# Four-group cross-attention with query, key, value and output projections plus residual

A Trainium2 kernel in raw Bass, and a series of changes to it. Each change is traced through the code, then its result is given.

`project_context` runs one program per engine that splits inputs and weights into HI and LO parts, multiplies them in three passes, and stores keys and values to DRAM. Its last run also starts attention: the first query products, scores and softmax rows are interleaved with its V tiles and K blocks. `attend` then runs 80 units (16 batches of five 128-channel blocks) through slots of eight steps, in which PE computes scores, ACT exponentiates, DVE takes maxima and sums, Pool subtracts the small groups' maxima, and sync packs and loads. Query products pass through one PSUM buffer, `m_ps`, and one SBUF buffer, `q_out`, while `qpack`, `kpack` and `vt` are small rings. Semaphores, many with counts per unit, pair or block, order most handovers between engines.

## The inputs

The reference program's inputs, by name, type and shape:

~~~text
x: float32 [16, 512, 640]
ctx_2048: float32 [16, 512, 1024]
L0_xattn_to_q_w: float32 [640, 640]
L0_xattn_to_k_w: float32 [1024, 640]
L0_xattn_to_v_w: float32 [1024, 640]
L0_xattn_to_k_object_w: float32 [1024, 640]
L0_xattn_to_v_object_w: float32 [1024, 640]
L0_xattn_to_k_others_w: float32 [1024, 640]
L0_xattn_to_v_others_w: float32 [1024, 640]
L0_xattn_to_k_ip_w: float32 [1024, 640]
L0_xattn_to_v_ip_w: float32 [1024, 640]
L0_xattn_to_out_w: float32 [640, 640]
L0_xattn_to_out_b: float32 [640]
~~~

## The kernel

This version passes the check below. Parts that the changes do not touch are left out, as marked.

~~~python
import math
from collections import namedtuple
from contextlib import ExitStack
import concourse.bass as bass
from concourse import mybir
ALU = mybir.AluOpType
ACT = mybir.ActivationFunctionType
AX_X = mybir.AxisListType.X
F32 = mybir.dt.float32
F32R = mybir.dt.float32r
BATCH = 16
TOK = 512
CH = 640
CTX = 1024
HD = 32
P = 128
QC = CH // P
CC = CTX // P
HPU = P // HD
N_TXT, N_OBJ, N_OTH = 77, 4, 4
SMALL = N_TXT + N_OBJ + N_OTH
REST = P - SMALL
GROUPS = 4
SCALE = float(HD) ** -0.5
HI, LO = 0, 1
PASSES = ((HI, HI), (HI, LO), (LO, HI))
IPN = TOK - SMALL + 1
REST_B = 8
RUN_LIST = ([("txt", 0), ("txt", 1), ("txt", 2), ("txt", 3), ("ip", 0), ("ip", 1), ("rest", 0), ("ip", 2), ("ip", 3),
             ("rest", 1)] + [("ip", b) for b in range(4, BATCH)])
RUNS = len(RUN_LIST)
TXT_BATCHES = ((0, 5), (5, 10), (10, 13), (13, 16))
TXT_ROWS = ((0, 384), (384, 768), (768, 1024), (1024, 1232))
LAST_TXT = 3
S_AFTER = {1: 0, 2: 1, 4: 2, 5: 3}
S_COLS = CH // 2
N_SM = BATCH * N_OBJ
SM = N_OBJ + N_OTH
KR = 5
K_COLS = SM + IPN
def v_tiles(n):
    return [(a, min(P, n - a)) for a in range(0, n, P)]
UNITS = BATCH * QC
QKR = 4
VR = 3
OR = 2
HR = 9
PR = 6
STEPS = 8
QT = TOK // P
KT = TOK // P
PAIRS = HPU * QT // 2
ITEMS = HPU * KT
DUOS = ITEMS // 2
ROWS_S = 3 * HD
TURN = 2 * GROUPS * HPU
ROWS_ST = ROWS_S + 2 * GROUPS
BLOCKS = ((HI, HI), (LO, HI), (HI, LO))
IP = GROUPS - 1
PARTS = ((0, HPU // 2), (HPU // 2, HPU))
PAIRS_UPTO = [2 * to for _, to in PARTS]
PRODUCTS = QC * len(PASSES)
Q_AHEAD = {5: (4, 8), 7: (11, 13)}
Q_BEHIND = {4: (0, 4), 5: (8, 11), 7: (13, 15)}
X_STEPS = {0: (0,), 1: (1,), 2: (2,), 3: (3,), 4: (4,)}
X_EARLY = 3
Y_LAG = 9
Y_AHEAD = {1: (0, 5), 3: (10, 15)}
Y_BEHIND = {1: (5, 10)}
FIRST = 4
LAST = UNITS - QC
LATE = UNITS - 2
Y_LATE = {k: (2 * k, min(2 * k + 2, PRODUCTS)) for k in range(STEPS)}
Attention = namedtuple("Attention", "sync_ops pool_ops pe_ops act_ops dve_ops wq wq_raw xs x_raw s_ps st_ps om_ps "
                                    "from_run_before from_values_weights from_values")
SyncOps = namedtuple("SyncOps", "load_rows pack_queries first_keys first_values rest")
PoolOps = namedtuple("PoolOps", "less_max rest")
PeOps = namedtuple("PeOps", "queries scores rest")
ActOps = namedtuple("ActOps", "rows rest")
DveOps = namedtuple("DveOps", "set_rows keep_queries rows rest")
def attention(nc, d):
    def sem(name):
        return nc.alloc_semaphore(name)
# ... lines 84 to 124 left out
    s_ps = nc.alloc_psum_tensor("s_ps", [P, 2, 2, 512], F32)
    st_ps = nc.alloc_psum_tensor("st_ps", [P, 2, 512], F32)
    om_ps = nc.alloc_psum_tensor("om_ps", [P, 2, 512], F32)
# ... lines 128 to 160 left out
    def unit(u):
        return 0 <= u < UNITS
    def use(u, ring):
        return u // ring + 1
# ... lines 165 to 184 left out
    def sync_ops(sp):
        def block_rows(u):
            return u // QC, slice(u % QC * P, (u % QC + 1) * P)
        def load_x(m, chunks):
            for c in chunks:
                if c < QC - 1:
                    sp.wait_ge(x_read, (m // QC - 1) * (QC - 1) + c + 1)
                else:
                    sp.wait_ge(q_acc, m)
                sp.dma_start(x_raw[:, c, :], d["xT"][m // QC, c * P:(c + 1) * P, :]).then_inc(x_in[c], 16)
        def pack_keys(u):
            r, (b, cols) = u % QKR, block_rows(u)
            if u >= QKR:
                sp.wait_ge(st_done, DUOS * (u - QKR + 1))
            for n, (_, part) in enumerate(BLOCKS):
                sp.dma_start(kpack[r][n * HD:(n + 1) * HD, :, :].bitcast(F32),
                             d["kT"][b, part, cols, :].rearrange("(j c) t -> c j t", c=HD)).then_inc(k_packed[r], 16)
        def pack_queries(u):
            r = u % QKR
            if u >= QKR:
                sp.wait_ge(st_done, DUOS * (u - QKR + 1))
            sp.wait_ge(q_lo, u + 1)
            for n, (part, _) in enumerate(BLOCKS):
                sp.dma_start(qpack[r][n * HD:(n + 1) * HD, :, :].bitcast(F32), q_out[:, part, :].bitcast(F32)).then_inc(q_packed[r], 16)
        def pack_lse(u):
            sp.wait_ge(lse_turned, u + 1)
            for b in range(QT):
                rows = qpack[u % QKR][ROWS_S:ROWS_ST, :, :].bitcast(F32).rearrange("c j (t b i) -> c j t b i", t=QT, b=QT)
                sp.dma_start(rows[:, :, :, b, :], lse_t[b * TURN:(b + 1) * TURN, :].bitcast(F32)
                             .rearrange("c (t i) -> c t i", t=QT)).then_inc(lse_packed[u % QKR], 16)
        def load_values(u):
            r, (b, cols) = u % VR, block_rows(u)
            if u >= VR:
                sp.wait_ge(pv_done, KT * (u - VR + 1))
            row = 0
            for g, n in (("txt", N_TXT), ("obj", N_OBJ), ("oth", N_OTH), ("rest", REST)):
                sp.dma_start(vt[r][row:row + n, 0, :], d[f"v_{g}_rows"][b * n:(b + 1) * n, cols]).then_inc(v_in[r], 16)
                row += n
            sp.dma_start(vt[r][:, 1:KT, :], d["v_ip_rows"][b, :, cols].rearrange("(t p) n -> p t n", p=P))\
                .then_inc(v_in[r], 16)
# ... lines 225 to 240 left out
            pack_keys(1)
            pack_queries(2)
            pack_keys(2)
        def first_values():
            load_values(0)
            load_values(1)
            pack_queries(3)
            pack_lse(0)
        def load_rows():
            sp.dma_start(small_rows, d["group_rows"]).then_inc(rows_in, 16)
        def slot(m):
            if unit(m - Y_LAG) and m - Y_LAG < LAST:
                load_residual(m - Y_LAG)
            if m == UNITS:
                load_last_residuals()
            if unit(m - 1) and m > FIRST:
                pack_queries(m - 1)
            if unit(m - 3):
                pack_lse(m - 3)
            if unit(m - 2):
                load_values(m - 2)
            if unit(m - Y_LAG):
                store_output(m - Y_LAG)
            if (m + 1) % QC == 0 and unit(m + 1):
                load_x(m + 1, range(X_EARLY))
            if unit(m):
                pack_keys(m)
            if (m + 1) % QC == 0 and unit(m + 1):
                load_x(m + 1, range(X_EARLY, QC))
        def rest():
            pack_keys(FIRST - 1)
            sp.dma_start(bias[:, :], d["bias"]).then_inc(const_in, 16)
            for c in range(QC):
                sp.dma_start(wo_raw[:, c, :], d["wo"][c * P:(c + 1) * P, :]).then_inc(wo_in[c], 16)
            for m in range(FIRST, UNITS + Y_LAG):
                slot(m)
            for r in range(OR):
                sp.wait_ge(y_out[r], 16 * len(range(r, LAST, OR)))
            sp.wait_ge(y_last, 16 * QC)
        return SyncOps(load_rows, pack_queries, first_keys, first_values, rest)
    def pool_ops(pool):
        def split_wo(c):
            pool.wait_ge(wo_in[c], 16)
            nc.gpsimd.tensor_copy(wo[:, HI, c, :], wo_raw[:, c, :]).then_inc(w_hi, 1)
            pool.wait_ge(w_hi, c + 1)
            nc.gpsimd.tensor_tensor(wo[:, LO, c, :], wo_raw[:, c, :], wo[:, HI, c, :].bitcast(F32),
                                    ALU.subtract).then_inc(w_lo, 1)
        def split_x(m, c):
            pool.wait_ge(x_in[c], 16 * (m // QC))
            nc.gpsimd.tensor_copy(xs[:, HI, c, :], x_raw[:, c, :]).then_inc(x_hi, 1)
            pool.wait_ge(x_hi, m - QC + c + 1)
            nc.gpsimd.tensor_tensor(xs[:, LO, c, :], x_raw[:, c, :], xs[:, HI, c, :].bitcast(F32),
                                    ALU.subtract).then_inc(x_lo, 1)
        def less_max(u, h):
            txt, two = small_groups(h)
            m_txt, m_two = small_stats(negmax, u, h)
            pool.wait_ge(row_max, 4 * u + 2 * (h + 1))
            nc.gpsimd.tensor_tensor(txt, txt, over_keys(m_txt, N_TXT), ALU.add).then_inc(sm_sub, 1)
            nc.gpsimd.tensor_tensor(two, two, over_keys(m_two, N_OBJ), ALU.add).then_inc(sm_sub, 1)
        def slot(m):
            for k in range(STEPS):
                if k in (3, 6) and unit(m - 2):
                    less_max(m - 2, k // 6)
                if m % QC == 0 and unit(m):
                    for c in X_STEPS.get(k, ()):
                        split_x(m, c)
                if m == FIRST + 2 and k < QC:
                    split_wo(k)
        def rest():
            nc.gpsimd.tensor_copy(kpack[FIRST - 1][ROWS_S:ROWS_ST, :, :],
                                  kpack[0][ROWS_S:ROWS_ST, :, :].bitcast(F32)).then_inc(rows_set, 1)
            pool.wait_ge(rows_set, QKR)
            for m in range(FIRST, UNITS + Y_LAG):
                slot(m)
        return PoolOps(less_max, rest)
    def pe_ops(pe):
        def scores(u, p):
            j, t0, n, r = p // 2, 2 * (p % 2), PAIRS * u + p, u % QKR
            if p == 0:
                pe.wait_ge(q_packed[r], 16 * len(BLOCKS) * use(u, QKR))
                pe.wait_ge(k_packed[r], 16 * len(BLOCKS) * use(u, QKR))
            if n >= 2:
                pe.wait_ge(s_exp, n - 1)
# ... lines 324 to 345 left out
        def values(u, kt):
# ... lines 347 to 355 left out
            last.then_inc(pv_done, 1)
        def queries(u, products):
            if products[0] == 0:
                if unit(u - Y_LAG):
                    pe.wait_ge(y_added, u - Y_LAG + 1)
                elif u > 0:
                    pe.wait_ge(q_lo, u)
            cols = slice(u % QC * P, (u % QC + 1) * P)
            for n in products:
                c, (pw, px) = n // len(PASSES), PASSES[n % len(PASSES)]
                if u > 0 and u % QC == 0 and n % len(PASSES) == 0:
                    pe.wait_ge(x_lo, u - QC + c + 1)
                last = nc.tensor.matmul(m_ps[:, :], wq[:, pw, c, cols], xs[:, px, c, :], start=(n == 0),
                                        stop=(n == PRODUCTS - 1))
                if u % QC == QC - 1 and n % len(PASSES) == len(PASSES) - 1 and c < QC - 1:
                    last.then_inc(x_read, 1)
            if products[-1] == PRODUCTS - 1:
                last.then_inc(q_acc, 1)
# ... lines 374 to 410 left out
        def slot(m):
            for k in range(STEPS):
                u, duo = duo_at(m, k)
                if unit(u):
                    scores_t(u, duo)
                if k in (0, 2, 4) and unit(m - 4):
                    values(m - 4, k // 2)
                products_at(m, k, Q_AHEAD, Y_AHEAD)
                u, p = pair_at(m, k + 1) if k + 1 < STEPS else pair_at(m + 1, 0)
                if unit(u):
                    scores(u, p)
                products_at(m, k, Q_BEHIND, Y_BEHIND)
                if k == 6 and unit(m - 4):
                    values(m - 4, k // 2)
# ... lines 425 to 437 left out
        def rest():
            scores_t(0, 0)
            scores_t(0, 1)
            scores(FIRST - 2, 2)
            for m in range(FIRST, LATE + 4):
                slot(m)
            for m in range(LATE + 4, UNITS + 4):
                late_slot(m)
            for w in range(LAST + 1, UNITS):
                output_upto_last(w)
            for w in range(LAST, UNITS):
                output_last(w)
        return PeOps(queries, scores, rest)
    def act_ops(act):
# ... lines 452 to 459 left out
        def ip_sums(u, p):
            j, t0, n, r = p // 2, 2 * (p % 2), PAIRS * u + p, u % VR
            act.wait_ge(s_max, 2 * (n + 1))
            for z in range(2):
                t = t0 + z
# ... lines 465 to 468 left out
        def small_exp(u, h):
            act.wait_ge(sm_sub, 4 * u + 2 * (h + 1))
            part = small[:, QT * PARTS[h][0]:QT * PARTS[h][1], :]
            nc.scalar.activation(part, part, ACT.Exp).then_inc(sm_exp, 1)
        def logs_of(u):
            act.wait_ge(sm_sum, 4 * u + 4)
            act.wait_ge(s_exp, PAIRS * (u + 1))
            if u > 0:
                act.wait_ge(lse_step, 3 * u)
            nc.scalar.activation(logs[:, :, :, :], sums[:, u % VR, :, :, :], ACT.Ln).then_inc(ln_done, 1)
        def slot(m):
            for k in range(STEPS):
                u, duo = duo_at(m, k)
                if unit(u):
                    prob(u, duo)
                rows(m, k)
        def rows(m, k):
            if k == 1 and unit(m - 3):
                logs_of(m - 3)
            u, p = pair_at(m, k)
            if unit(u):
                ip_sums(u, p)
            if k == 0 and unit(m - 3):
                small_exp(m - 3, 1)
            if k == 3 and unit(m - 2):
                small_exp(m - 2, 0)
        def rest():
            prob(0, 0)
            prob(0, 1)
            for m in range(FIRST, UNITS + Y_LAG):
                slot(m)
        return ActOps(rows, rest)
    def dve_ops(dve):
        def set_rows():
            dve.wait_ge(rows_in, 16)
            for r in range(QKR - 1):
                nc.vector.tensor_copy(kpack[r][ROWS_S:ROWS_ST, :, :],
                                      small_rows.unsqueeze(1).to_broadcast([2 * GROUPS, HPU, TOK])).then_inc(rows_set, 1)
        def pair_max(u, p):
            j, t0, n, r = p // 2, 2 * (p % 2), PAIRS * u + p, u % VR
            dve.wait_ge(s_done, n + 1)
            nc.vector.tensor_reduce(negmax[:, r, IP, j, t0:t0 + 2], s_ps[:, n % 2, :, SMALL:TOK], AX_X, ALU.max,
                                    negate=True).then_inc(s_max, 1)
            for h, (first, _) in enumerate(PARTS):
                if p == 2 * first and u > 0:
                    dve.wait_ge(sm_sum, 4 * (u - 1) + 2 + 2 * h)
            if n == 0:
                dve.wait_ge(rows_set, QKR - 1)
            w = j * QT + t0
            nc.vector.tensor_copy(small[:, w:w + 2, :], s_ps[:, n % 2, :, 0:SMALL]).then_inc(s_max, 1)
        def small_max(u, h):
            txt, two = small_groups(h)
            m_txt, m_two = small_stats(negmax, u, h)
            dve.wait_ge(s_max, 2 * PAIRS * u + 2 * PAIRS_UPTO[h])
            nc.vector.tensor_reduce(m_txt, txt, AX_X, ALU.max, negate=True).then_inc(row_max, 1)
            nc.vector.tensor_reduce(m_two, two, AX_X, ALU.max, negate=True).then_inc(row_max, 1)
        def small_sums(u, h):
            txt, two = small_groups(h)
            s_txt, s_two = small_stats(sums, u, h)
            dve.wait_ge(sm_exp, 2 * u + h + 1)
            nc.vector.tensor_reduce(s_txt, txt, AX_X, ALU.add).then_inc(sm_sum, 1)
            nc.vector.tensor_reduce(s_two, two, AX_X, ALU.add).then_inc(sm_sum, 1)
        def neg_lse(u):
            hi, lo = (neglse2[:, :, part, :, :].rearrange("p t g j -> p g j t") for part in (HI, LO))
            dve.wait_ge(ln_done, u + 1)
            nc.vector.tensor_tensor(neglse[:, :, :, :], negmax[:, u % VR, :, :, :], logs[:, :, :, :],
                                    ALU.subtract).then_inc(lse_step, 1)
            dve.wait_ge(lse_step, 3 * u + 1)
            nc.vector.tensor_copy(hi, neglse[:, :, :, :]).then_inc(lse_step, 1)
            dve.wait_ge(lse_step, 3 * u + 2)
            nc.vector.tensor_tensor(lo, neglse[:, :, :, :], hi.bitcast(F32), ALU.subtract).then_inc(lse_step, 1)
        def turn_lse(u):
            dve.wait_ge(lse_step, 3 * u + 3)
            if u > 0:
                dve.wait_ge(lse_packed[(u - 1) % QKR], 16 * QT * use(u - 1, QKR))
            nc.vector.transpose(lse_t[:, :].bitcast(F32).rearrange("c (t i) -> c t i", t=QT), neglse2[:, :, :, :, :].bitcast(F32).rearrange("p t a g j -> p t (a g j)")).then_inc(lse_turned, 1)
        def keep_queries(u):
            dve.wait_ge(q_acc, u + 1)
            if u > 0:
                dve.wait_ge(q_packed[(u - 1) % QKR], 16 * len(BLOCKS) * use(u - 1, QKR))
            nc.vector.tensor_scalar(q_out[:, HI, :], m_ps[:, :], SCALE, None, ALU.mult).then_inc(q_hi, 1)
            dve.wait_ge(q_hi, u + 1)
            nc.vector.scalar_tensor_tensor(out=q_out[:, LO, :], in0=m_ps[:, :], scalar=SCALE,
                                           in1=q_out[:, HI, :].bitcast(F32), op0=ALU.mult,
                                           op1=ALU.subtract).then_inc(q_lo, 1)
        def heads_hi(u):
            dve.wait_ge(pv_done, KT * (u + 1))
            if u >= HR:
                dve.wait_ge(y_done, (u - HR) // QC * QC + QC)
            nc.vector.tensor_copy(heads[:, u % HR, HI, :], o_ps[:, :]).then_inc(o_hi, 1)
        def heads_lo(u):
            dve.wait_ge(o_hi, u + 1)
            nc.vector.tensor_tensor(heads[:, u % HR, LO, :], o_ps[:, :], heads[:, u % HR, HI, :].bitcast(F32),
                                    ALU.subtract).then_inc(o_lo, 1)
        def add_output(w):
            dve.wait_ge(y_done, w + 1)
            if w < LAST:
                dve.wait_ge(res_in[w % OR], 16 * use(w, OR))
            else:
                dve.wait_ge(res_last[w - LAST], 16)
            nc.vector.scalar_tensor_tensor(out=output_rows(w), in0=product_bank(w),
                                           scalar=bias[:, w % QC:w % QC + 1], in1=output_rows(w),
                                           op0=ALU.add, op1=ALU.add).then_inc(y_added, 1)
        def slot(m):
            for k in range(STEPS):
                if k == 0 and unit(m - 5):
                    heads_hi(m - 5)
                    heads_lo(m - 5)
                row_work(m, k)
                if k == (3 if m < LATE + 4 else STEPS - 1) and unit(m - Y_LAG):
                    add_output(m - Y_LAG)
                if k == 4 and unit(m - 2):
                    small_sums(m - 2, 0)
# ... lines 582 to 593 left out
                small_max(m - 2, k // 5)
        def rows(m, k):
            row_work(m, k)
            if k == 4 and unit(m - 2):
                small_sums(m - 2, 0)
        def rest():
            dve.wait_ge(const_in, 16)
            for m in range(FIRST, UNITS + Y_LAG):
                slot(m)
        return DveOps(set_rows, keep_queries, rows, rest)
    return Attention(sync_ops, pool_ops, pe_ops, act_ops, dve_ops, wq, wq_raw, xs, x_raw, s_ps, st_ps, om_ps,
                     from_run_before, from_values_weights, from_values)
def project_context(nc, d):
    att = d["attention"] = attention(nc, d)
    wq, wq_raw, xs, x_raw = att.wq, att.wq_raw, att.xs, att.x_raw
    v_ps, k_ps, t_ps = att.s_ps, att.st_ps, att.om_ps
    with ExitStack() as ctx:
        def sb(name, shape, dt):
            return ctx.enter_context(nc.sbuf_tensor(name, shape, dt))
        def sem(name):
            return ctx.enter_context(nc.semaphore(name))
        def landing_sb(name, shape):
            base = -(-nc.sbuf_base // 32) * 32
            return sb(name, shape, F32R), nc.alloc_sbuf_tensor_at(f"{name}_raw", shape, F32, offset=base)
        def top_sb(name, shape, dt, room):
            return nc.alloc_sbuf_tensor_at(name, shape, dt, offset=nc.sbuf_usable_end // P * P - room)
        w_bytes, small_bytes, rows_bytes, eye_bytes = 2 * CC * CH * 4, CC * 2 * N_SM * 4, CH * 4, P * 4
# ... lines 621 to 654 left out
        W = {"k_txt": (0, 16), "v_ip": (0, 32), "v_txt": (1, 16), "v_sm0": (1, 48), "v_sm1": (1, 80),
             "k_sm0": (2, 32), "k_sm1": (2, 64), "k_ip": (2, 80)}
        def group_of(run):
            return RUN_LIST[run][0]
# ... lines 659 to 667 left out
        def k_from(run):
            if group_of(run) == "ip":
                return 1
            return TXT_BATCHES[run][0] * N_TXT - txt_tokens(run)[0]
# ... lines 672 to 689 left out
        ORDER = []
# ... lines 691 to 700 left out
        SPLITS = {}
        def spread(kind, which, first, counts):
            at, n = ORDER.index(first), 0
            for i, count in enumerate(counts):
# ... lines 705 to 720 left out
                spread("c", run, ("k", run - 1, 1), (2, 2, 2, 2))
        for n in range(QC):
            SPLITS.setdefault(("k", RUNS - 2, n), []).extend((("q", 0, n), ("x", 0, n)))
        NUMBER = {piece: n for n, piece in enumerate(piece for step in ORDER for piece in SPLITS.get(step, ()))}
        def split_upto(*lots):
            return 1 + max(NUMBER[(kind, which, CC - 1)] for kind, which in lots)
        FIRST_S = {(m, q): n for n, (m, q) in enumerate([(1, 5), (1, 7), (2, 1), (2, 3), (2, 5), (2, 7), (3, 1), (3, 3), (3, 5), (3, 7)])}
        FIRST_Q = tuple(range(len(FIRST_S), len(FIRST_S) + 3))
        FIRST_S.update({(QC - 1, 2 * z + 1): FIRST_Q[-1] + 1 + z for z in range(4)})
        FIRST_LAST = FIRST_Q[-1] + 5
        FIRST_EXP = {("k", RUNS - 1, 1): (0, 3), ("k", RUNS - 1, 2): (3, 7), ("k", RUNS - 1, 3): (7, 14),
                     ("k", RUNS - 1, 4): (14, 18)}
        FIRST_MAX = {("k", RUNS - 1, 0): (0, 1), ("k", RUNS - 1, 1): (1, 5), ("k", RUNS - 1, 2): (5, 9),
                     ("k", RUNS - 1, 3): (9, 16), ("k", RUNS - 1, 4): (16, 18)}
        FIRST_LESS = {2: ((0, 0), (0, 1)), 3: ((1, 0),), 4: ((1, 1),)}
        def first_step(n):
            return (n + PAIRS + STEPS - 2) // STEPS, (n + PAIRS + STEPS - 2) % STEPS
        def weight_of(part, run):
            g = group_of(run)
            return f"{part}_{'ip' if g == 'rest' else g}"
        def k_place(run, m):
            if run == 0 and m >= 2:
                return (t_ps[:, 0, :], t_ps[:, 1, :], v_ps[:, 1, 0, :])[m - 2]
            return k_ps[:, (k_base[run] + m) % 2, :]
        def k_cols(run):
            if group_of(run) == "ip":
                return SM, 1, IPN - 1
            return 0, k_from(run) % 2, (TXT_BATCHES[run][1] - TXT_BATCHES[run][0]) * N_TXT
        block = ctx.enter_context(nc.Block())
        @block.sync
        def _(sp):
            def load_c(run, n):
                g, at = RUN_LIST[run]
                rows = slice(n * P, (n + 1) * P)
                if g == "ip":
                    src = d["ctxT"][at, rows, TOK - IPN:TOK]
                elif g == "txt":
                    src = d["ctxT_txt"][rows, slice(*txt_tokens(run))]
                else:
                    src = d[f"ctxT_{g}"][rows, at * width(run):(at + 1) * width(run)]
                if run >= 2 and n == 0:
                    sp.wait_ge(v_acc, v_base[run - 1])
                sp.dma_start(c_raw[run % 2][:, LO, n, 0:width(run)], src).then_inc(c_in[run % 2][n], 16)
            def load_w(name, n):
# ... lines 765 to 793 left out
            for n in range(CC):
                load_w("k_ip", n)
            sp.wait_ge(k_acc, k_base[LAST_TXT + 1])
            for n in range(CC):
                load_w("v_ip", n)
# ... lines 799 to 811 left out
            sp.wait_ge(s_acc, 4)
            sp.wait_ge(sv_stored, 32)
            for n in range(QC):
                sp.dma_start(wq_raw[:, n, :], d["wq"][n * P:(n + 1) * P, :]).then_inc(wq_in[n], 16)
# ... lines 816 to 818 left out
            first = att.sync_ops(sp)
            sp.wait_ge(v_acc, v_base[RUNS - 1])
            first.load_rows()
            for u in (0, 1):
                first.pack_queries(u)
            sp.wait_ge(v_acc, v_base[RUNS])
            for r in range(KR):
                sp.wait_ge(k_stored[r], 32 * len(range(r, k_base[RUN_LIST.index(("ip", 0)) + 1], KR)))
            first.first_keys()
            for r in range(2):
                sp.wait_ge(v_stored[r], 16 * len(range(r, v_base[RUNS], 2)))
            first.first_values()
        @block.scalar
        def _(act):
            def split_hi(kind, which, n):
                if kind == "q":
                    act.wait_ge(wq_in[n], 16)
                    nc.scalar.activation(wq[:, HI, n, :], wq_raw[:, n, :], ACT.Copy).then_inc(piece_hi, 1)
                elif kind == "x":
                    act.wait_ge(x_in[n], 16)
                    nc.scalar.activation(xs[:, HI, n, :], x_raw[:, n, :], ACT.Copy).then_inc(piece_hi, 1)
                elif kind == "w":
                    slot, landed = W[which]
                    act.wait_ge(w_in[slot][n], landed)
                    nc.scalar.activation(w[slot][:, HI, n, :], w_raw[slot][:, LO, n, :], ACT.Copy).then_inc(piece_hi, 1)
                else:
                    b, wd = which % 2, width(which)
                    act.wait_ge(c_in[b][n], 16 * (which // 2 + 1))
                    nc.scalar.activation(c[b][:, HI, n, 0:wd], c_raw[b][:, LO, n, 0:wd], ACT.Copy).then_inc(piece_hi, 1)
            def keep_k(run, m):
                k0, (to, at, n) = k_base[run] + m, k_cols(run)
                act.wait_ge(k_acc, k0 + 1)
                if k0 >= KR:
                    act.wait_ge(k_stored[k0 % KR], 32 * (k0 // KR))
                nc.scalar.activation(k_out[:, k0 % KR, HI, to:to + n], k_place(run, m)[:, at:at + n], ACT.Copy).then_inc(k_hi, 1)
            def store_k(run, m):
                k0, (g, at), rows = k_base[run] + m, RUN_LIST[run], slice(m * P, (m + 1) * P)
                act.wait_ge(k_lo, k0 + 1)
                if g == "ip":
                    act.wait_ge(k_fill, k0 - k_base[LAST_TXT + 1] + 1)
                for part in (HI, LO):
                    if g == "ip":
                        dst = d["kT"][at, part, rows, N_TXT:TOK]
                        src = k_out[:, k0 % KR, part, 0:SM + IPN - 1]
                    else:
                        dst = d["kT"][slice(*TXT_BATCHES[run]), part, rows, 0:N_TXT].rearrange("b p t -> p b t")
                        src = k_out[:, k0 % KR, part, 0:k_cols(run)[2]].rearrange("p (b t) -> p b t", t=N_TXT)
                    nc.scalar.dma_start(dst, src.bitcast(F32)).then_inc(k_stored[k0 % KR], 16)
            def keep_v(run, t):
                v0, rows = v_base[run] + t, tiles(run)[t][1]
                act.wait_ge(v_acc, v0 + 1)
                if v0 >= 2:
                    act.wait_ge(v_stored[v0 % 2], 16 * (v0 // 2))
                nc.scalar.activation(v_out[0:rows, v0 % 2, :].rearrange("p (a n) -> p a n", a=2),
                                     v_ps[0:rows, v0 % 2, :, 0:CH // 2], ACT.Copy).then_inc(v_sb, 1)
            def store_v(run, t):
# ... lines 875 to 877 left out
                else:
                    a += txt_tokens(run)[0] if g == "txt" else at * width(run)
                    dst = d[f"v_{g}_rows"][a:a + rows, :]
                act.wait_ge(v_sb, v0 + 1)
                nc.scalar.dma_start(dst, v_out[0:rows, v0 % 2, :]).then_inc(v_stored[v0 % 2], 16)
            def keep_s(n):
                act.wait_ge(s_acc, n + 1)
                if n == 2:
                    act.wait_ge(t_done, 1)
                nc.scalar.activation(s_rows[:, n % 2 * S_COLS:(n % 2 + 1) * S_COLS], t_ps[:, n % 2, 0:S_COLS],
                                     ACT.Copy).then_inc(s_sb, 1)
            def store_s(n):
                if n == 3:
                    act.wait_ge(s_sb, 4)
                    for z, g in enumerate(("obj", "oth")):
                        nc.scalar.dma_start(d[f"v_{g}_rows"], s_rows[z * N_SM:(z + 1) * N_SM, :]).then_inc(sv_stored, 16)
            def keep_t():
                act.wait_ge(t_done, 1)
                nc.scalar.activation(k_small[:, HI, 0:4, :].rearrange("p m t -> p (m t)"), t_ps[:, 0, :], ACT.Copy).then_inc(ks_hi, 1)
                nc.scalar.activation(k_small[:, HI, 4, :], t_ps[:, 1, 0:P], ACT.Copy).then_inc(ks_hi, 1)
# ... lines 898 to 907 left out
            def store(step):
                kind, a, b = step
                if kind == "k":
                    store_k(a, b)
                elif kind == "v":
                    store_v(a, b)
                elif kind == "s":
                    store_s(a)
# ... lines 916 to 921 left out
                if i > 0:
                    store(ORDER[i - 1])
                if step in FIRST_EXP:
                    for n in range(*FIRST_EXP[step]):
                        first.rows(*first_step(n))
            store(ORDER[-1])
            for r in range(KR):
                act.wait_ge(k_stored[r], 32 * len(range(r, k_base[RUNS], KR)))
            for r in range(2):
                act.wait_ge(v_stored[r], 16 * len(range(r, v_base[RUNS], 2)))
            act.wait_ge(sv_stored, 32)
        @block.vector
        def _(dve):
            def split_lo(kind, which, n):
                dve.wait_ge(piece_hi, NUMBER[(kind, which, n)] + 1)
                if kind == "q":
                    hi, lo, raw = wq[:, HI, n, :], wq[:, LO, n, :], wq_raw[:, n, :]
                elif kind == "x":
                    hi, lo, raw = xs[:, HI, n, :], xs[:, LO, n, :], x_raw[:, n, :]
                elif kind == "w":
                    slot = W[which][0]
                    hi, lo, raw = w[slot][:, HI, n, :], w[slot][:, LO, n, :], w_raw[slot][:, LO, n, :]
                else:
                    b, wd = which % 2, width(which)
                    hi, lo, raw = c[b][:, HI, n, 0:wd], c[b][:, LO, n, 0:wd], c_raw[b][:, LO, n, 0:wd]
                nc.vector.tensor_tensor(lo, raw, hi.bitcast(F32), ALU.subtract).then_inc(piece_lo, 1)
            def keep_k(run, m):
                k0, (to, at, n) = k_base[run] + m, k_cols(run)
                dve.wait_ge(k_hi, k0 + 1)
                nc.vector.tensor_tensor(k_out[:, k0 % KR, LO, to:to + n], k_place(run, m)[:, at:at + n],
                                        k_out[:, k0 % KR, HI, to:to + n].bitcast(F32), ALU.subtract).then_inc(k_lo, 1)
            def keep_t():
                dve.wait_ge(ks_hi, 2)
                nc.vector.tensor_tensor(k_small[:, LO, 0:4, :].rearrange("p m t -> p (m t)"), t_ps[:, 0, :],
                                        k_small[:, HI, 0:4, :].rearrange("p m t -> p (m t)").bitcast(F32),
                                        ALU.subtract).then_inc(ks_lo, 1)
                nc.vector.tensor_tensor(k_small[:, LO, 4, :], t_ps[:, 1, 0:P], k_small[:, HI, 4, :].bitcast(F32),
                                        ALU.subtract).then_inc(ks_lo, 1)
            first = att.dve_ops(dve)
            for step in ORDER:
                for piece in SPLITS.get(step, ()):
                    split_lo(*piece)
                if step == ("k", RUNS - 1, 0):
                    for u in range(FIRST - 1):
                        first.keep_queries(u)
                    dve.wait_ge(v_acc, v_base[RUNS])
                    first.set_rows()
                if step[0] == "k":
                    keep_k(step[1], step[2])
                elif step[0] == "t":
                    keep_t()
                if step in FIRST_MAX:
                    for n in range(*FIRST_MAX[step]):
                        first.rows(*first_step(n))
                        if n == FIRST_Q[-1]:
                            first.keep_queries(FIRST - 1)
        @block.gpsimd
        def _(pool):
            def fill_small(run, m):
                k0, b = k_base[run] + m, RUN_LIST[run][1]
                pool.wait_ge(k_hi, k0 + 1)
                src = k_small[:, :, m, :].rearrange("p a (g t) -> p a g t", g=2)[:, :, :, b * N_OBJ:(b + 1) * N_OBJ]
                nc.gpsimd.tensor_copy(k_out[:, k0 % KR, :, 0:SM].rearrange("p a (g t) -> p a g t", g=2), src).then_inc(k_fill, 1)
            pool.wait_ge(ks_lo, 2)
            first = att.pool_ops(pool)
            for kind, run, m in ORDER:
                if kind == "k" and group_of(run) == "ip":
                    fill_small(run, m)
                    if run == RUNS - 1:
                        for u, h in FIRST_LESS.get(m, ()):
                            first.less_max(u, h)
        @block.tensor
        def _(pe):
            def k_first():
                for q in range(CC):
                    pe.wait_ge(piece_lo, NUMBER[("c", 0, q)] + 1)
                    for m in range(QC):
                        for z, (pw, px) in enumerate(PASSES):
                            last = nc.tensor.matmul(k_place(0, m)[:, 0:k_width(0)], w[0][:, pw, q, m * P:(m + 1) * P],
                                                    c[0][:, px, q, 0:k_width(0)], start=(q == 0 and z == 0),
                                                    stop=(q == CC - 1 and z == len(PASSES) - 1))
                        if q == CC - 1:
                            last.then_inc(k_acc, 1)
            first = att.pe_ops(pe)
            def first_scores(n):
                if n == 0:
                    pe.wait_ge(v_sb, v_base[RUNS])
                first.scores(n // PAIRS, n % PAIRS)
            def k_block(run, m):
                k0, n, name = k_base[run] + m, k_width(run), weight_of("k", run)
                a = 0 if group_of(run) == "ip" else k_from(run) - k_from(run) % 2
                if m == 0:
                    pe.wait_ge(piece_lo, split_upto(("c", run), ("w", name)))
                pe.wait_ge(k_lo, k0 - 1 if k0 >= QC + 2 else 2)
                for q in range(CC):
                    for z, (pw, px) in enumerate(PASSES):
                        last = nc.tensor.matmul(k_place(run, m)[:, 0:n], w[W[name][0]][:, pw, q, m * P:(m + 1) * P],
                                                c[run % 2][:, px, q, a:a + n], start=(q == 0 and z == 0),
                                                stop=(q == CC - 1 and z == len(PASSES) - 1))
                    if q == CC - 1:
                        last.then_inc(k_acc, 1)
                    if run == RUNS - 1 and (m, q) in FIRST_S:
                        first_scores(FIRST_S[(m, q)])
            def v_tile(run, t):
                v0, (a, rows), name = v_base[run] + t, tiles(run)[t], weight_of("v", run)
                if t == 0:
                    pe.wait_ge(piece_lo, split_upto(("c", run), ("w", name)))
                if v0 == 1:
                    pe.wait_ge(k_lo, QC)
                if v0 >= 2:
                    pe.wait_ge(v_sb, v0 - 1)
                for half in range(2):
                    for q in range(CC):
                        for z, (px, pw) in enumerate(PASSES):
                            last = nc.tensor.matmul(v_ps[0:rows, v0 % 2, half, 0:CH // 2], c[run % 2][:, px, q, a:a + rows],
                                                    w[W[name][0]][:, pw, q, half * (CH // 2):(half + 1) * (CH // 2)],
                                                    start=(q == 0 and z == 0), stop=(q == CC - 1 and z == len(PASSES) - 1))
                last.then_inc(v_acc, 1)
            def small(n):
                slot, landed = W[("k_sm0", "k_sm1", "v_sm0", "v_sm1")[n]]
                pe.wait_ge(cs_in, 32)
                if n < 2:
                    pe.wait_ge(k_lo, QC)
                else:
                    pe.wait_ge(ks_lo, 2)
                for q in range(CC):
                    pe.wait_ge(w_in[slot][q], landed)
                    for g in range(2):
                        last = nc.tensor.matmul(t_ps[g * N_SM:(g + 1) * N_SM, n % 2, 0:S_COLS],
                                                c_small[:, q, g * N_SM:(g + 1) * N_SM],
                                                w_raw[slot][:, LO, q, g * S_COLS:(g + 1) * S_COLS],
                                                start=(q == 0), stop=(q == CC - 1))
                last.then_inc(s_acc, 1)
            def small_transposes():
                pe.wait_ge(eye_in, 16)
                pe.wait_ge(s_sb, 2)
                for m in range(QC):
                    last = nc.tensor.transpose(t_ps[:, m // 4, m % 4 * P:(m % 4 + 1) * P], s_rows[:, m * P:(m + 1) * P], eye[:, :])
                last.then_inc(t_done, 1)
            for kind, a, b in ORDER:
                if kind == "k" and a == 0:
                    if b == 0:
                        k_first()
                elif kind == "k":
                    if (a, b) == (RUNS - 1, QC - 1):
                        for z, n in enumerate(FIRST_Q):
                            first.queries(FIRST - 1, range(z * PRODUCTS // len(FIRST_Q), (z + 1) * PRODUCTS // len(FIRST_Q)))
                            first_scores(n)
                    k_block(a, b)
                elif kind == "v":
                    if a == RUNS - 1:
                        if b == 0:
                            pe.wait_ge(piece_lo, 1 + max(NUMBER[("q", 0, QC - 1)], NUMBER[("x", 0, QC - 1)]))
                            pe.wait_ge(s_sb, 4)
                        first.queries(b, range(PRODUCTS))
                    v_tile(a, b)
                elif kind == "s":
                    small(a)
                else:
                    small_transposes()
            first_scores(FIRST_LAST)
def attend(nc, d):
    att = d["attention"]
    with ExitStack() as ctx:
        block = ctx.enter_context(nc.Block())
        @block.sync
        def _(sp):
            att.sync_ops(sp).rest()
        @block.gpsimd
        def _(pool):
            att.pool_ops(pool).rest()
        @block.tensor
        def _(pe):
            att.pe_ops(pe).rest()
        @block.scalar
        def _(act):
            att.act_ops(act).rest()
        @block.vector
        def _(dve):
            att.dve_ops(dve).rest()
WEIGHTS = {"k_txt": "to_k_w", "v_txt": "to_v_w", "k_obj": "to_k_object_w", "v_obj": "to_v_object_w",
           "k_oth": "to_k_others_w", "v_oth": "to_v_others_w", "k_ip": "to_k_ip_w", "v_ip": "to_v_ip_w",
           "wq": "to_q_w", "wo": "to_out_w"}
def build(nc, d):
    project_context(nc, d)
    attend(nc, d)
def kernel(**inputs):
# ... lines 1109 to 1131 left out
    for name, a in host.items():
        arrays[f"in_{name}"] = _np.ascontiguousarray(a)
        d[name] = nc.dram_tensor(f"in_{name}", a.shape, F32, kind="ExternalInput").ap()
    d["kT"] = nc.dram_tensor("kT", (BATCH, 2, CH, TOK), F32, kind="Internal").ap()
    for g, n in (("txt", N_TXT), ("obj", N_OBJ), ("oth", N_OTH), ("rest", REST)):
        d[f"v_{g}_rows"] = nc.dram_tensor(f"v_{g}_rows", (BATCH * n, CH), F32, kind="Internal").ap()
    d["v_ip_rows"] = nc.dram_tensor("v_ip_rows", (BATCH, TOK - P, CH), F32, kind="Internal").ap()
    d["yT"] = nc.dram_tensor("out_yT", (BATCH, CH, TOK), F32, kind="ExternalOutput").ap()
# ... lines 1140 to 1143 left out
~~~

## The check

Each version is built for the chip and then run in the instruction-level simulator with its race detector on. The run must end, and the outputs must be finite and agree with the reference within bounds. A version can fail by a data race (a PSUM bank conflict among them), a semaphore race, a deadlock, NaN or inf, wrong values, a read of memory that it has not written, or a refusal by the build. The simulator fills memory that was never written with NaN and refuses most reads of bytes that still belong to an earlier tile.

## Change 1, to the kernel above

~~~diff
--- before.py
+++ after.py
@@ -244,7 +244,6 @@
         def first_values():
             load_values(0)
             load_values(1)
-            pack_queries(3)
             pack_lse(0)
         def load_rows():
             sp.dma_start(small_rows, d["group_rows"]).then_inc(rows_in, 16)
@@ -268,12 +267,14 @@
             if (m + 1) % QC == 0 and unit(m + 1):
                 load_x(m + 1, range(X_EARLY, QC))
         def rest():
+            pack_queries(FIRST - 1)
             pack_keys(FIRST - 1)
-            sp.dma_start(bias[:, :], d["bias"]).then_inc(const_in, 16)
-            for c in range(QC):
-                sp.dma_start(wo_raw[:, c, :], d["wo"][c * P:(c + 1) * P, :]).then_inc(wo_in[c], 16)
             for m in range(FIRST, UNITS + Y_LAG):
                 slot(m)
+                if m == FIRST:
+                    sp.dma_start(bias[:, :], d["bias"]).then_inc(const_in, 16)
+                    for c in range(QC):
+                        sp.dma_start(wo_raw[:, c, :], d["wo"][c * P:(c + 1) * P, :]).then_inc(wo_in[c], 16)
             for r in range(OR):
                 sp.wait_ge(y_out[r], 16 * len(range(r, LAST, OR)))
             sp.wait_ge(y_last, 16 * QC)
@@ -561,6 +562,8 @@
             nc.vector.tensor_tensor(heads[:, u % HR, LO, :], o_ps[:, :], heads[:, u % HR, HI, :].bitcast(F32),
                                     ALU.subtract).then_inc(o_lo, 1)
         def add_output(w):
+            if w == 0:
+                dve.wait_ge(const_in, 16)
             dve.wait_ge(y_done, w + 1)
             if w < LAST:
                 dve.wait_ge(res_in[w % OR], 16 * use(w, OR))
@@ -597,7 +600,7 @@
             if k == 4 and unit(m - 2):
                 small_sums(m - 2, 0)
         def rest():
-            dve.wait_ge(const_in, 16)
+            keep_queries(FIRST - 1)
             for m in range(FIRST, UNITS + Y_LAG):
                 slot(m)
         return DveOps(set_rows, keep_queries, rows, rest)
@@ -724,15 +727,15 @@
         NUMBER = {piece: n for n, piece in enumerate(piece for step in ORDER for piece in SPLITS.get(step, ()))}
         def split_upto(*lots):
             return 1 + max(NUMBER[(kind, which, CC - 1)] for kind, which in lots)
-        FIRST_S = {(m, q): n for n, (m, q) in enumerate([(1, 5), (1, 7), (2, 1), (2, 3), (2, 5), (2, 7), (3, 1), (3, 3), (3, 5), (3, 7)])}
-        FIRST_Q = tuple(range(len(FIRST_S), len(FIRST_S) + 3))
-        FIRST_S.update({(QC - 1, 2 * z + 1): FIRST_Q[-1] + 1 + z for z in range(4)})
-        FIRST_LAST = FIRST_Q[-1] + 5
-        FIRST_EXP = {("k", RUNS - 1, 1): (0, 3), ("k", RUNS - 1, 2): (3, 7), ("k", RUNS - 1, 3): (7, 14),
-                     ("k", RUNS - 1, 4): (14, 18)}
-        FIRST_MAX = {("k", RUNS - 1, 0): (0, 1), ("k", RUNS - 1, 1): (1, 5), ("k", RUNS - 1, 2): (5, 9),
-                     ("k", RUNS - 1, 3): (9, 16), ("k", RUNS - 1, 4): (16, 18)}
-        FIRST_LESS = {2: ((0, 0), (0, 1)), 3: ((1, 0),), 4: ((1, 1),)}
+        FIRST_S = {(1, 5): 0, (1, 7): 1}
+        FIRST_Q = (2, 3, 4)
+        FIRST_S.update({(m, 2 * z + 1): 4 * m - 3 + z for m in (2, 3, 4) for z in range(4)})
+        FIRST_LAST = 17
+        FIRST_EXP = {("k", RUNS - 1, 1): (0, 7), ("k", RUNS - 1, 2): (7, 11), ("k", RUNS - 1, 3): (11, 15),
+                     ("k", RUNS - 1, 4): (15, 18)}
+        FIRST_MAX = {("k", RUNS - 1, 0): (0, 1), ("k", RUNS - 1, 1): (1, 8), ("k", RUNS - 1, 2): (8, 12),
+                     ("k", RUNS - 1, 3): (12, 16), ("k", RUNS - 1, 4): (16, 18)}
+        FIRST_LESS = {1: (0, 0), 2: (0, 1), 3: (1, 0), 4: (1, 1)}
         def first_step(n):
             return (n + PAIRS + STEPS - 2) // STEPS, (n + PAIRS + STEPS - 2) % STEPS
         def weight_of(part, run):
@@ -962,7 +965,7 @@
                 for piece in SPLITS.get(step, ()):
                     split_lo(*piece)
                 if step == ("k", RUNS - 1, 0):
-                    for u in range(FIRST - 1):
+                    for u in range(2):
                         first.keep_queries(u)
                     dve.wait_ge(v_acc, v_base[RUNS])
                     first.set_rows()
@@ -974,7 +977,7 @@
                     for n in range(*FIRST_MAX[step]):
                         first.rows(*first_step(n))
                         if n == FIRST_Q[-1]:
-                            first.keep_queries(FIRST - 1)
+                            first.keep_queries(2)
         @block.gpsimd
         def _(pool):
             def fill_small(run, m):
@@ -988,8 +991,8 @@
                 if kind == "k" and group_of(run) == "ip":
                     fill_small(run, m)
                     if run == RUNS - 1:
-                        for u, h in FIRST_LESS.get(m, ()):
-                            first.less_max(u, h)
+                        if m in FIRST_LESS:
+                            first.less_max(*FIRST_LESS[m])
         @block.tensor
         def _(pe):
             def k_first():
@@ -1063,9 +1066,9 @@
                     if b == 0:
                         k_first()
                 elif kind == "k":
-                    if (a, b) == (RUNS - 1, QC - 1):
+                    if (a, b) == (RUNS - 1, 2):
                         for z, n in enumerate(FIRST_Q):
-                            first.queries(FIRST - 1, range(z * PRODUCTS // len(FIRST_Q), (z + 1) * PRODUCTS // len(FIRST_Q)))
+                            first.queries(2, range(z * PRODUCTS // len(FIRST_Q), (z + 1) * PRODUCTS // len(FIRST_Q)))
                             first_scores(n)
                     k_block(a, b)
                 elif kind == "v":
@@ -1073,13 +1076,15 @@
                         if b == 0:
                             pe.wait_ge(piece_lo, 1 + max(NUMBER[("q", 0, QC - 1)], NUMBER[("x", 0, QC - 1)]))
                             pe.wait_ge(s_sb, 4)
-                        first.queries(b, range(PRODUCTS))
+                        if b < 2:
+                            first.queries(b, range(PRODUCTS))
                     v_tile(a, b)
                 elif kind == "s":
                     small(a)
                 else:
                     small_transposes()
             first_scores(FIRST_LAST)
+            first.queries(FIRST - 1, range(PRODUCTS))
 def attend(nc, d):
     att = d["attention"]
     with ExitStack() as ctx:
~~~

The change moves unit 2's query products into the last run's K blocks and unit 3's to the projection's end, respaces the first scores, and issues the bias and wo loads later. Two things are to be checked: whether FIRST_S, FIRST_MAX, FIRST_EXP and FIRST_LESS order every wait behind work that can run, and whether unit FIRST - 1's product stays in m_ps until keep_queries in rest reads it.

PE's scores now come as 0 and 1 in K block 1, 2 to 4 among `first.queries(2, ...)`, then 5–8, 9–12 and 13–16 in blocks 2, 3 and 4, and 17 last. Scores n await `s_exp` n - 1, so blocks 2, 3 and 4 need ACT's pairs up to 6, 10 and 14, which is where `FIRST_EXP` ends in blocks 1, 2 and 3. `FIRST_MAX` leads at 7, 11 and 15, and for m up to 3 the scores for its rows of block m come no later than block m + 1, whose own matmuls await only `k_lo` of block m - 1. ACT's rows 5, 10 and 13 await `sm_sub` 2, 4 and 6, which `FIRST_LESS` supplies in blocks 1, 2 and 3. `keep_queries(2)` awaits `q_acc` 3, issued before scores 4. Each wait has its producer ahead of it.

`first.queries(FIRST - 1, range(PRODUCTS))` ends the tensor program and raises `q_acc` to 4, as `keep_queries(FIRST - 1)` awaits. The next query product, `queries(4)`, awaits `q_lo` 4, which is raised by that call's second and last read of `m_ps`. The product therefore stays until it is read. The bias load stands behind sync's `slot(FIRST)`, and DVE awaits `const_in` only in `add_output(0)`, in its `slot(9)`, so DVE's earlier slots can serve that slot.

Verdict: it passes the check.

Result: the version passed the check.

## Change 2, to the kernel above

~~~diff
--- before.py
+++ after.py
@@ -268,12 +268,14 @@
             if (m + 1) % QC == 0 and unit(m + 1):
                 load_x(m + 1, range(X_EARLY, QC))
         def rest():
+            pack_queries(FIRST - 1)
             pack_keys(FIRST - 1)
-            sp.dma_start(bias[:, :], d["bias"]).then_inc(const_in, 16)
-            for c in range(QC):
-                sp.dma_start(wo_raw[:, c, :], d["wo"][c * P:(c + 1) * P, :]).then_inc(wo_in[c], 16)
             for m in range(FIRST, UNITS + Y_LAG):
                 slot(m)
+                if m == FIRST:
+                    sp.dma_start(bias[:, :], d["bias"]).then_inc(const_in, 16)
+                    for c in range(QC):
+                        sp.dma_start(wo_raw[:, c, :], d["wo"][c * P:(c + 1) * P, :]).then_inc(wo_in[c], 16)
             for r in range(OR):
                 sp.wait_ge(y_out[r], 16 * len(range(r, LAST, OR)))
             sp.wait_ge(y_last, 16 * QC)
@@ -307,6 +309,7 @@
                 if m == FIRST + 2 and k < QC:
                     split_wo(k)
         def rest():
+            pool.wait_ge(sm_sub, 4 * (FIRST - 2))
             nc.gpsimd.tensor_copy(kpack[FIRST - 1][ROWS_S:ROWS_ST, :, :],
                                   kpack[0][ROWS_S:ROWS_ST, :, :].bitcast(F32)).then_inc(rows_set, 1)
             pool.wait_ge(rows_set, QKR)
~~~

The change adds pack_queries(FIRST - 1) at the start of sync's rest, issues the bias and wo loads after slot(FIRST), and adds a Pool wait on sm_sub. Two things are to be checked: whether sync can finish slot(FIRST) while DVE's rest stands at its const_in wait, and whether q_packed[FIRST - 1] counts one packing per use of qpack[FIRST - 1].

DVE's `rest` still opens with `dve.wait_ge(const_in, 16)`, and sync now issues the bias load only after `slot(FIRST)`. In that slot `pack_lse(1)` awaits `lse_turned` 2. `turn_lse(1)` needs `neg_lse(1)`, which needs `ln_done` 2 from `logs_of(1)`, and ACT issues that in `slot(4)`, past the projection's rows. DVE's turn therefore lies behind its `const_in` wait, and sync and DVE would deadlock.

An earlier fault is met first, because `pack_queries(FIRST - 1)` is the first statement of sync's `rest`. `first_values` still holds `pack_queries(3)`, so `qpack[3]` is packed twice. For u = 3, below `QKR`, the function skips its `st_done` wait and awaits only `q_lo` 4, which the first packing had already seen. No line awaits `q_packed[3]` between the two sets of DMAs, and issue order on one queue does not order their writes. The second set writes `qpack[3]` while the first may still be writing it: a data race. The count also reaches 96, which `scores(7, 0)` takes for unit 7's packing.

Verdict: it fails with a data race.

Result: the version failed with a data race.

~~~text
RaceCondition: Single-core race (core 0)
WRITE(qpack3_64) without proper synchronization with prior op WRITE(qpack3_64) that updates q_packed3 to 16, but this WRITE only waited on q_packed3 >= 0. Both are SDMA packets (numbered per (queue, engine) ring, over the whole run, in the order their producers registered them): prior is packets on HWDGE queue of SP (qSPDynamicHW) engines 0,1,2,3,4,5,6,7,8,9,10,11,12,13,14,15 (#314 on engine 0); current is packets on HWDGE queue of SP (qSPDynamicHW) engines 0,1,2,3,4,5,6,7,8,9,10,11,12,13,14,15 (#321 on engine 0): same ring (engine 0), but no packet from #314 up to (not including) #321 carries [cut]
[cut]
~~~

## Change 3, on top of change 1

~~~diff
--- before.py
+++ after.py
@@ -1076,15 +1076,13 @@
                         if b == 0:
                             pe.wait_ge(piece_lo, 1 + max(NUMBER[("q", 0, QC - 1)], NUMBER[("x", 0, QC - 1)]))
                             pe.wait_ge(s_sb, 4)
-                        if b < 2:
-                            first.queries(b, range(PRODUCTS))
+                        first.queries(b, range(PRODUCTS))
                     v_tile(a, b)
                 elif kind == "s":
                     small(a)
                 else:
                     small_transposes()
             first_scores(FIRST_LAST)
-            first.queries(FIRST - 1, range(PRODUCTS))
 def attend(nc, d):
     att = d["attention"]
     with ExitStack() as ctx:
~~~

The change issues queries(b) with every V tile of the last run and drops the call for unit FIRST - 1 at the end of the tensor program. Two things are to be checked: whether m_ps holds unit FIRST - 1's product when keep_queries(FIRST - 1) reads it, and whether every query product written to m_ps is ordered against the keep_queries call that reads the previous one.

In the last run `first.queries(b, range(PRODUCTS))` now stands with all three V tiles, so units 0, 1 and 2 raise `q_acc` to 3. Before K block 2 `first.queries(2, ...)` runs again in three slices and raises it to 4. No call computes unit 3: the one at the end is gone, and the attention slots go on with unit 4. In DVE's `rest`, `keep_queries(FIRST - 1)` awaits `q_acc` 4, which the repeat has met, and `m_ps` still holds unit 2's product.

The repeat awaits `q_lo` 2, raised when unit 1 was moved, and overwrites unit 2's unread product with the same sums. `keep_queries(2)` follows row 4, whose `pair_max` awaits `s_done` 5. Scores 4 are issued after the repeat's last slice, and matmuls complete in program order. `queries(4)` awaits `q_lo` 4, so it follows `keep_queries(FIRST - 1)`. The accesses are ordered and the program ends.

Unit 3, heads 12–15 of batch 0, thus multiplies its keys by the queries of heads 8–11. The output projection spreads the error over batch 0: wrong values.

Verdict: it gives wrong values.

Result: the version gave wrong values.

~~~text
output 0 (16, 512, 640): relative error 4.416e-02 (under 2e-2 is asked for); farthest at (0, 458, 316): -0.3824843168258667 for 1.3476331233978271
~~~
